# A change to a kernel

A Trainium2 kernel in Tile. Each change is traced through the code before it is run; then its result is given, and at the end why.

## The kernel

This version passes the check below.

~~~python
import math
from contextlib import ExitStack
import concourse.bass as bass
import concourse.tile as tile
from concourse import mybir
from concourse.masks import make_identity
from concourse._compat import with_exitstack
F32 = mybir.dt.float32
BF16 = mybir.dt.bfloat16
AF = mybir.ActivationFunctionType
ALU = mybir.AluOpType
AX = mybir.AxisListType
PSUM = bass.MemoryType.PSUM
DRAM = bass.MemoryType.DRAM
P = 128
BLK = 16
EPS = 1e-5
TINY = 1e-12
DOWN = 1.0 - 2.0**-23
UP = 1.0 + 2.0**-23
STEEP = 0.47 * math.log(2.0)
LEAST = math.log(1.05 * 2.0**22)
SLOW = 1e-20
LONG = 1e30
T = 512
SG = 4
D4 = P // SG
NQ = P // D4
NG = 4
FB = 256
SPLIT = 10
END_Y = 2
PROJECTED = 43
QUIET = 9
ENOUGH = 2.0
MOST = 6.0
TAIL = 12
def blocks(ap):
    return ap.rearrange("p (n b) -> p n b", b=BLK)
def spread(scale, n):
    return scale.unsqueeze(2).to_broadcast([P, n, BLK])
def step_of(nc, pool, v, K, steep, name, bufs=1):
    m = pool.tile([P, K], BF16, tag="qm", name=f"qm_{name}", bufs=bufs)
    nc.scalar.activation(m, v, AF.Abs)
    nc.scalar.activation(m, m, AF.Exp, bias=steep, scale=STEEP)
    return m
def quantize(nc, pool, p_small, x, K, steep, name):
    n = K // BLK
    small = p_small.tile([P, 3, n], F32, tag="ah", name=f"qp_{name}")
    top, sc, rs = small[:, 0, :], small[:, 1, :], small[:, 2, :]
    nc.vector.tensor_reduce(top, blocks(x), AX.X, ALU.max, apply_absolute_value=True)
    nc.vector.tensor_scalar(sc, top, 1.0 / 6.0, TINY, ALU.mult, ALU.max)
    scs = pool.tile([P, n], F32, tag="qs", name=f"qs_{name}")
    nc.vector.tensor_copy(scs, sc)
    nc.vector.reciprocal(rs, sc)
    nc.vector.tensor_scalar(rs, rs, DOWN, None, ALU.mult)
    v = pool.tile([P, K], F32, tag="qv", name=f"qv_{name}")
    nc.vector.tensor_tensor(blocks(v), blocks(x), spread(rs, n), ALU.mult)
    m = step_of(nc, pool, v, K, steep, name, 2)
    nc.gpsimd.tensor_tensor(v, v, m, ALU.add)
    nc.gpsimd.tensor_tensor(v, v, m, ALU.subtract)
    nc.gpsimd.tensor_tensor(blocks(v), blocks(v), spread(scs, n), ALU.mult)
    return v
class Net:
    def __init__(self, tc, ctx, x, W_in, conv_w, conv_b, W_x, A_log, D_param, dt_bias, W_out,
                 w_gate, w_up, w_down, out):
        self.tc, self.nc = tc, tc.nc
        nc = self.nc
        B, L, self.DM = x.shape
        self.x = x.rearrange("b l h -> (b l) h")
        self.out = out.rearrange("b l h -> (b l) h")
        self.DI, self.DS = A_log.shape
        self.FF = w_gate.shape[0]
        self.KM, self.J, self.KF = self.DM // P, self.DI // P, self.FF // P
        self.NS = 2 * self.DS + 1
        self.H0 = conv_w.shape[2] - 1
        self.steps = L // T
        self.n = B * L // T
        self.TT = T // P
        J, DS, DM = self.J, self.DS, self.DM
        dram = ctx.enter_context(tc.tile_pool(name="scratch", bufs=1, space=DRAM))
        self.dpool = ctx.enter_context(tc.tile_pool(name="md", bufs=2, space=DRAM))
        cpool = ctx.enter_context(tc.tile_pool(name="mc", bufs=1))
        self.pool = ctx.enter_context(tc.tile_pool(name="mp", bufs=2))
        self.p_a = ctx.enter_context(tc.tile_pool(name="p_a", bufs=2, space=PSUM))
        self.p_y = ctx.enter_context(tc.tile_pool(name="p_y", bufs=1, space=PSUM))
        self.p_mm = ctx.enter_context(tc.tile_pool(name="p_mm", bufs=3, space=PSUM))
        def scratch(name, shape):
            return dram.tile(shape, F32, tag=name, name=name)
        n = range(self.n)
        self.xnT_d = [scratch(f"xnT{c}", [P, self.KM, T]) for c in n]
        self.xqT_d = [scratch(f"xqT{c}", [P, self.KM, T]) for c in n]
        self.hT_d = [scratch(f"hT{c}", [P, self.KF, T]) for c in n]
        self.r_d = [scratch(f"rd{t}", [P, DM]) for t in range(self.n * self.TT)]
        self.r_seen = set()
        self.pieces = [(f, min(FB, self.FF - f)) for f in range(0, self.FF, FB)]
        self.gu_d = [
            scratch(f"gu{i}", [P, 2, self.KM, w]) for i, (_, w) in enumerate(self.pieces)
        ]
        self.dT_d = scratch("dT", [P, self.KF, DM])
        self.weights_of = (w_gate, w_up, w_down)
        ident = cpool.tile([P, P], F32, tag="ident", name="ident")
        make_identity(nc, ident)
        self.ident = ident
        self.eps = cpool.tile([P, 1], F32, tag="eps", name="eps")
        nc.vector.memset(self.eps, EPS)
        self.steep = cpool.tile([P, 1], F32, tag="steep", name="steep")
        nc.vector.memset(self.steep, LEAST)
        self.Wx = cpool.tile([P, J, self.NS], F32, tag="Wx", name="Wx")
        nc.scalar.dma_start(self.Wx, W_x.rearrange("(j p) n -> p j n", p=P))
        self.Wout = cpool.tile([P, J, DM], F32, tag="Wout", name="Wout")
        nc.scalar.dma_start(self.Wout, W_out.rearrange("(j p) m -> p j m", p=P))
        self.cw = cpool.tile([P, J, self.H0 + 1], F32, tag="cw", name="cw")
        nc.scalar.dma_start(self.cw, conv_w.rearrange("(j p) o c -> p j (o c)", p=P))
        vecs = []
        for name, v in (("cb", conv_b), ("dtb", dt_bias), ("Dp", D_param)):
            vt = cpool.tile([P, J], F32, tag=name, name=name)
            nc.scalar.dma_start(vt, v.rearrange("(j p) -> p j", p=P))
            vecs.append(vt)
        self.cb, self.dtb, Dp = vecs
        self.A = cpool.tile([P, J * NQ, NG], F32, tag="A", name="A")
        self.state = cpool.tile([P, J * NQ, NG], F32, tag="state", name="state")
        A_all = self.pool.tile([P, J * NQ, DS], F32, tag="z", name="A_all", bufs=1)
        for s in range(SG):
            rows = slice(s * D4, (s + 1) * D4)
            nc.scalar.dma_start(A_all[rows], A_log.rearrange("(g d) n -> d g n", d=D4))
            nc.scalar.activation(
                self.A[rows],
                A_all[rows].rearrange("d g (q s) -> d g q s", s=SG)[:, :, :, s],
                AF.Exp,
            )
        nc.vector.tensor_scalar(self.A, self.A, -1.0, -SLOW, ALU.mult, ALU.min)
        self.long = cpool.tile([P, NQ // 2], F32, tag="long", name="long")
        nc.vector.memset(self.long, LONG)
        self.over = cpool.tile([P, J, self.H0], F32, tag="over", name="over")
        self.summed = cpool.tile([P, D4], F32, tag="summed", name="summed")
        nc.vector.tensor_tensor(self.summed, ident[:, :D4], ident[:, D4 : 2 * D4], ALU.add)
        for s in range(2, SG):
            nc.vector.tensor_tensor(
                self.summed, self.summed, ident[:, s * D4 : (s + 1) * D4], ALU.add
            )
        self.Dd = cpool.tile([P, J, P], F32, tag="Dd", name="Dd")
        for j in range(J):
            nc.vector.tensor_scalar(self.Dd[:, j, :], ident, Dp[:, j : j + 1], None, ALU.mult)
        self.Win_v = W_in.rearrange("(k p) n -> p k n", p=P)
    def transposed(self, pp, src, n, name):
        nc = self.nc
        st = pp.tile([P, 8, P], F32, tag="st", name=f"st_{name}")
        for k0 in range(0, n, 4):
            kn = min(4, n - k0)
            pt = self.p_mm.tile([P, 4, P], F32, tag="mm", name=f"pt_{name}_{k0}")
            for k in range(kn):
                nc.tensor.transpose(pt[:, k, :], src[:, (k0 + k) * P : (k0 + k + 1) * P], self.ident)
            nc.scalar.copy(st[:, k0 : k0 + kn, :], pt[:, :kn, :])
        return st
    def prepare_gate_up(self, pp, g, r0):
        nc = self.nc
        w = self.weights_of[g]
        rn = min(2, self.KF - r0)
        wt = pp.tile([P, 2, self.DM], F32, tag="wt", name=f"wt_{g}_{r0}")
        nc.sync.dma_start(
            wt[:, :rn, :], w[r0 * P : (r0 + rn) * P, :].rearrange("(r p) k -> p r k", p=P)
        )
        flat = wt[:, :rn, :].rearrange("p r k -> p (r k)")
        wq = quantize(nc, pp, self.p_a, flat, rn * self.DM, self.steep, f"w{g}_{r0}")
        st = self.transposed(pp, wq, rn * self.KM, f"{g}_{r0}")
        for r in range(rn):
            f, o = divmod((r0 + r) * P, FB)
            nc.sync.dma_start(
                self.gu_d[f][:, g, :, o : o + P], st[:, r * self.KM : (r + 1) * self.KM, :]
            )
    def prepare_down(self, pp, r, k0):
        nc = self.nc
        kn = min(8, self.KF - k0)
        wt = pp.tile([P, 2 * self.DM], F32, tag="wt", name=f"wt_d_{r}_{k0}")
        nc.sync.dma_start(
            wt[:, : kn * P], self.weights_of[2][r * P : (r + 1) * P, k0 * P : (k0 + kn) * P]
        )
        wq = quantize(nc, pp, self.p_a, wt[:, : kn * P], kn * P, self.steep, f"wd_{r}_{k0}")
        st = self.transposed(pp, wq, kn, f"d_{r}_{k0}")
        nc.sync.dma_start(self.dT_d[:, k0 : k0 + kn, r * P : (r + 1) * P], st[:, :kn, :])
    def normalize(self, pp, c, half):
        nc = self.nc
        G = self.TT // 2
        H = self.DM
        name = f"{c}_{half}"
        t0 = c * T + half * G * P
        xg = pp.tile([P, G, H], F32, tag="wt", name=f"xg_{name}")
        nc.sync.dma_start(xg, self.x[t0 : t0 + G * P, :].rearrange("(i p) h -> p i h", p=P))
        stats = pp.tile([P, G, 6], F32, tag="stat", name=f"stat_{name}")
        mv = pp.tile([P, G, 2], F32, tag="mv", name=f"mv_{name}")
        for i in range(G):
            nc.vector.bn_stats(stats[:, i, :], xg[:, i, :])
            nc.vector.bn_aggr(mv[:, i, :], stats[:, i, :])
        var = mv[:, :, 1]
        rstd = pp.tile([P, G], F32, tag="rstd", name=f"rstd_{name}")
        nc.scalar.activation(rstd, var, AF.Sqrt, bias=self.eps)
        nc.vector.reciprocal(rstd, rstd)
        err = pp.tile([P, G], F32, tag="err", name=f"err_{name}")
        nc.vector.tensor_tensor(err, rstd, rstd, ALU.mult)
        nc.vector.scalar_tensor_tensor(err, var, EPS, err, ALU.add, ALU.mult)
        nc.vector.tensor_scalar(err, err, -0.5, 1.5, ALU.mult, ALU.add)
        nc.vector.tensor_tensor(rstd, rstd, err, ALU.mult)
        xn = pp.tile([P, G, H], F32, tag="wa", name=f"xn_{name}")
        for i in range(G):
            nc.vector.tensor_scalar(
                xn[:, i, :], xg[:, i, :], mv[:, i, 0:1], rstd[:, i : i + 1],
                ALU.subtract, ALU.mult,
            )
        flat = xn.rearrange("p i h -> p (i h)")
        xq = quantize(nc, pp, self.p_a, flat, G * H, self.steep, f"x{name}")
        for src, dst in ((flat, self.xnT_d), (xq, self.xqT_d)):
            st = self.transposed(pp, src, G * self.KM, f"{dst[c].name}_{half}")
            for i in range(G):
                o = (half * G + i) * P
                nc.sync.dma_start(
                    dst[c][:, :, o : o + P], st[:, i * self.KM : (i + 1) * self.KM, :]
                )
    def later(self, n, work, bank=None, key=None, act=0.0):
        self.due.setdefault(self.now + n, []).append((work, bank, key, act))
        if not self.timed:
            self.issue()
    def issue(self):
        used, kept = 0.0, []
        while self.due.get(self.now):
            item = work, bank, key, act = self.due[self.now].pop(0)
            if key in [i[2] for i in kept] or (act and used >= ENOUGH and self.timed):
                kept.append(item)
                continue
            used += act
            work()
            for b in bank or ():
                b[1] = False
        self.due.pop(self.now, None)
        if kept:
            self.due[self.now + 1] = kept + self.due.get(self.now + 1, [])
        if not self.timed and self.due:
            self.now = min(self.due)
            self.issue()
    def bank(self, shape, name):
        assert self.room()
        b = [self.p_mm.tile(shape, F32, tag="mm", name=name), True]
        self.banks.append(b)
        return b
    def room(self, whose=None):
        return whose in self.partly or len(self.banks) < 3 or not self.banks[-3][1]
    def part(self, whose, us):
        self.partly.add(whose)
        yield us
        self.partly.remove(whose)
    def begin(self, c):
        nc = self.nc
        s = Step()
        s.c, s.first, s.last = c, c % self.steps == 0, c % self.steps == self.steps - 1
        s.xT = self.pool.tile([P, self.KM, T], F32, tag="xT", name=f"xT_{c}", bufs=1)
        nc.sync.dma_start(s.xT, self.xnT_d[c])
        s.xc = self.pool.tile([P, self.J, T], F32, tag="xc", name=f"xc_{c}", bufs=1)
        s.z, s.xz_d, s.dd_d, s.reps = {}, [None] * self.J, [None] * self.J, [None] * self.J
        s.B, s.C, s.active, s.convolved = [None] * NG, [None] * NG, 0, 0
        s.carry = [None] * self.J
        return s
    def weights(self, s, j, off, name):
        w = self.pool.tile([P, self.KM, P], F32, tag="w", name=f"w{name}_{s.c}_{j}", bufs=3)
        self.nc.sync.dma_start(w, self.Win_v[:, :, off + j * P : off + (j + 1) * P])
        return w
    def project_x(self, s, j, w):
        nc, c, H0 = self.nc, s.c, self.H0
        b = self.bank([P, T], f"px_{c}_{j}")
        px = b[0]
        for k in range(self.KM):
            nc.tensor.matmul(
                px, w[:, k, :], s.xT[:, k, :], start=(k == 0), stop=(k == self.KM - 1)
            )
        def convolve():
            ca = s.xc[:, j, :]
            nc.scalar.activation(
                ca, px, AF.Identity, bias=self.cb[:, j : j + 1], scale=self.cw[:, j, H0 : H0 + 1]
            )
            taps = []
            for k in range(H0):
                if k % 2 == 0:
                    tile_ = self.pool.tile([P, 2, T], F32, tag="dd", name=f"taps_{c}_{j}_{k}")
                taps.append(tile_[:, k % 2, :])
                nc.scalar.activation(taps[k], px, AF.Copy, scale=self.cw[:, j, k : k + 1])
            def add():
                over = self.over[:, j, :]
                tt = nc.gpsimd.tensor_tensor
                for k in range(H0):
                    tt(ca[:, H0 - k :], ca[:, H0 - k :], taps[k][:, : T - H0 + k], ALU.add)
                if not s.first:
                    tt(ca[:, :H0], ca[:, :H0], over, ALU.add)
                if not s.last:
                    nc.gpsimd.tensor_copy(over, taps[0][:, T - H0 :])
                    for k in range(1, H0):
                        tt(over[:, : H0 - k], over[:, : H0 - k], taps[k][:, T - H0 + k :], ALU.add)
                s.convolved += 1
            self.later(1, add, key="a")
        self.later(1, convolve, [b], "a", 2.8)
    def project_z(self, s, j, w):
        nc, c = self.nc, s.c
        h, i = divmod(j, 2)
        b = self.bank([P, T], f"pz_{c}_{j}")
        for k in range(self.KM):
            nc.tensor.matmul(
                b[0], w[:, k, :], s.xT[:, k, :], start=(k == 0), stop=(k == self.KM - 1)
            )
        def copy():
            if i == 0:
                s.z[h] = self.pool.tile([P, 2, T], F32, tag="z", name=f"z_{c}_{h}", bufs=1)
            nc.scalar.copy(s.z[h][:, i, :], b[0])
        self.later(1, copy, [b], "a", 0.6)
    def silus(self, s, h):
        nc = self.nc
        if s.convolved < 2 * (h + 1):
            self.later(1, lambda: self.silus(s, h), None, "a", 4.7)
            return
        xs, z = s.xc[:, 2 * h : 2 * h + 2, :], s.z[h]
        nc.scalar.activation(xs, xs, AF.Silu)
        nc.scalar.activation(z, z, AF.Silu)
        def store():
            for i, j in enumerate((2 * h, 2 * h + 1)):
                d = self.dpool.tile([P, 2, T], F32, tag=f"xz{j}", name=f"xz_{s.c}_{j}")
                nc.sync.dma_start(d[:, 0, :], s.xc[:, j, :])
                nc.sync.dma_start(d[:, 1, :], z[:, i, :])
                s.xz_d[j] = d
        s.active += 1
        self.later(1, store, key="a")
    def parameters(self, s):
        nc, c = self.nc, s.c
        b = self.bank([P, T], f"ps_{c}")
        ps = b[0]
        for j in range(self.J):
            nc.tensor.matmul(
                ps[: self.NS, :], self.Wx[:, j, :], s.xc[:, j, :],
                start=(j == 0), stop=(j == self.J - 1),
            )
            if j == 3:
                yield from self.part("ahead", 3.5)
        def store():
            ssm = self.pool.tile([P, T], F32, tag="row", name=f"ssm_{c}", bufs=1)
            nc.scalar.copy(ssm[: self.NS, :], ps[: self.NS, :])
            s.ssm_d = self.dpool.tile([self.NS, T], F32, tag="ssm_d", name=f"ssm_d_{c}")
            nc.sync.dma_start(s.ssm_d, ssm[: self.NS, :])
        def row():
            s.row = self.pool.tile([P, T], F32, tag="row", name=f"row_{c}", bufs=1)
            nc.sync.dma_start(
                s.row, s.ssm_d[2 * self.DS : self.NS, :].to_broadcast([P, T])
            )
        self.later(1, store, [b], "a", 0.6)
        self.later(2, row, key="a")
        for h in range(self.J // 2):
            self.later(4 + 3 * h, lambda h=h: self.steps_of(s, h), None, "a", 4.0)
    def fetch_bc(self, s, name, q):
        t = self.pool.tile([P, T], F32, tag=f"{name}{q}", name=f"{name}{q}_{s.c}", bufs=1)
        for i in range(SG):
            r = (self.DS if name == "C" else 0) + q * SG + i
            self.nc.sync.dma_start(
                t[i * D4 : (i + 1) * D4, :], s.ssm_d[r : r + 1, :].to_broadcast([D4, T])
            )
        (s.C if name == "C" else s.B)[q] = t
    def steps_of(self, s, h):
        nc, c = self.nc, s.c
        dds = []
        for j in (2 * h, 2 * h + 1):
            dd = self.pool.tile([P, 2, T], F32, tag="dd", name=f"dd_{c}_{j}")
            nc.scalar.activation(dd[:, 0, :], s.row, AF.Softplus, bias=self.dtb[:, j : j + 1])
            dds.append(dd)
        def rest():
            for j, dd in zip((2 * h, 2 * h + 1), dds):
                nc.gpsimd.tensor_tensor(dd[:, 1, :], dd[:, 0, :], s.xc[:, j, :], ALU.mult)
                d = self.dpool.tile([P, 2, T], F32, tag=f"ddd{j}", name=f"ddd_{c}_{j}")
                nc.sync.dma_start(d, dd)
                s.dd_d[j] = d
        self.later(1, rest, key="a")
    def fetch(self, s, j, n):
        if n == 0:
            s.reps[j] = self.pool.tile([P, NQ, 2, T], F32, tag="rep", name=f"rep_{s.c}_{j}")
        self.nc.sync.dma_start(
            s.reps[j][n * D4 : (n + 1) * D4], s.dd_d[j].rearrange("(g d) o t -> d g o t", d=D4)
        )
    def separate(self, s, j):
        nc = self.nc
        if not s.first:
            v = s.carry[j] = self.pool.tile(
                [P, NQ // 2, NG], F32, tag="carry", name=f"carry_{s.c}_{j}"
            )
            for i in range(NQ // 2):
                nc.scalar.activation(
                    v[:, i, :], self.A[:, j * NQ + 2 * i + 1, :], AF.Exp,
                    scale=s.reps[j][:, 2 * i + 1, 0, 0:1],
                )
        nc.scalar.copy(s.reps[j][:, 1::2, 0, 0], self.long)
    def ahead(self, s):
        ws = [self.weights(s, 0, 0, "x"), self.weights(s, 0, self.DI, "z"),
              self.weights(s, 1, 0, "x")]
        yield 0.0
        for j in range(self.J):
            self.project_x(s, j, ws[0])
            if j + 1 < self.J:
                ws.append(self.weights(s, j + 1, self.DI, "z"))
            yield 3.5
            self.project_z(s, j, ws[1])
            del ws[:2]
            if j + 2 < self.J:
                ws.append(self.weights(s, j + 2, 0, "x"))
            if j % 2:
                self.later(3, lambda h=j // 2: self.silus(s, h), None, "a", 4.7)
            yield 3.5
        while s.active < self.J // 2:
            yield 0.0
        yield from self.parameters(s)
        yield 3.5
    def make_u(self, s, j, q, h):
        u = self.pool.tile([P, 2, T], F32, tag="u", name=f"u_{s.c}_{j}_{q}_{h}", bufs=3)
        self.nc.gpsimd.tensor_tensor(
            u, s.reps[j][:, h : h + 2, 1, :], s.B[q].unsqueeze(1).to_broadcast([P, 2, T]), ALU.mult
        )
        self.us.append(u)
    def make_a(self, s, j, q, h):
        nc = self.nc
        if q == h == 0:
            self.separate(s, j)
        ah = self.p_a.tile([P, 2, T], F32, tag="ah", name=f"ah_{s.c}_{j}_{q}_{h}")
        for i in range(2):
            g = j * NQ + h + i
            nc.scalar.activation(
                ah[:, i, :], s.reps[j][:, h + i, 0, :], AF.Exp, scale=self.A[:, g, q : q + 1]
            )
        if not s.first:
            first = self.us[len(self.ahs)][:, 1, 0:1]
            nc.scalar.activation(
                first, self.state[:, j * NQ + h + 1, q : q + 1], AF.Identity, bias=first,
                scale=s.carry[j][:, h // 2, q : q + 1],
            )
        self.ahs.append(ah)
    def scan(self, s, j, q, h):
        nc = self.nc
        ah, u = self.ahs.pop(0), self.us.pop(0)
        g = j * NQ + h
        a = ah.rearrange("p i t -> p (i t)")
        nc.vector.tensor_tensor_scan(
            a, a, u.rearrange("p i t -> p (i t)"),
            0.0 if s.first else self.state[:, g, q : q + 1], ALU.mult, ALU.add,
        )
        if not s.last:
            nc.vector.tensor_copy(self.state[:, g : g + 2, q], ah[:, :, T - 1])
        hc = self.pool.tile([P, 2, T], F32, tag="hc", name=f"hc_{s.c}_{j}_{q}_{h}", bufs=4)
        nc.vector.tensor_tensor(hc, ah, s.C[q].unsqueeze(1).to_broadcast([P, 2, T]), ALU.mult)
        s.hcs.append(hc)
    def sum_states(self, s, j, q):
        nc, c = self.nc, s.c
        hcs = [s.hcs.pop(0) for _ in range(2)]
        if q == 0:
            s.py = self.p_y.tile([P, T], F32, tag="py", name=f"py_{c}_{j}")
            nc.tensor.matmul(s.py, self.Dd[:, j, :], s.xcr, start=True, stop=False)
        for i in range(NQ):
            nc.tensor.matmul(
                s.py[i * D4 : (i + 1) * D4, :], self.summed, hcs[i // 2][:, i % 2, :],
                start=False, stop=(q == NG - 1),
            )
        if q == 0 and j + 1 < self.J:
            self.later(1, lambda: self.fetch_x(s, j + 1))
        if q == NG - 1:
            self.later(1, lambda: self.gate(s, j))
    def fetch_x(self, s, j):
        s.xcr = self.pool.tile([P, T], F32, tag="xcr", name=f"xcr_{s.c}_{j}", bufs=1)
        self.nc.sync.dma_start(s.xcr, s.xz_d[j][:, 0, :])
    def fetch_z(self, s, j):
        s.zr = self.pool.tile([P, T], F32, tag="zr", name=f"zr_{s.c}_{j}", bufs=1)
        self.nc.sync.dma_start(s.zr, s.xz_d[j][:, 1, :])
    def gate(self, s, j):
        if j == 0:
            s.y = self.pool.tile([P, self.J, T], F32, tag="y", name=f"y_{s.c}", bufs=1)
        self.nc.vector.tensor_tensor(s.y[:, j, :], s.py, s.zr, ALU.mult)
        if j + 1 < self.J:
            self.later(1, lambda: self.fetch_z(s, j + 1))
    def rest(self, pool, t):
        seen = t in self.r_seen
        r = pool.tile([P, self.DM], F32, tag="r", name=f"r_{t}_{seen}")
        self.nc.sync.dma_start(r, self.r_d[t] if seen else self.x[t * P : (t + 1) * P, :])
        return r
    def add(self, t, r, b):
        nc = self.nc
        tok = slice(t * P, (t + 1) * P)
        seen = t in self.r_seen
        self.r_seen.add(t)
        self.later(1, lambda: nc.vector.tensor_tensor(r, r, b[0], ALU.add), [b], t)
        self.later(2, lambda: nc.sync.dma_start(self.out[tok, :] if seen else self.r_d[t], r), key=t)
    def finish(self, s):
        nc = self.nc
        rs = [self.rest(self.pool, s.c * self.TT)]
        yield 0.0
        for i in range(self.TT):
            t = s.c * self.TT + i
            if i:
                rs.append(self.rest(self.pool, t))
            b = self.bank([P, self.DM], f"po_{t}")
            for j in range(self.J):
                nc.tensor.matmul(
                    b[0], s.y[:, j, i * P : (i + 1) * P], self.Wout[:, j, :],
                    start=(j == 0), stop=(j == self.J - 1),
                )
                if j == 3:
                    yield from self.part("finish", 3.6)
            self.add(t, rs[i], b)
            yield 3.6
    def gate_up(self, fp, chunks):
        nc = self.nc
        order = [(c, n) for c in chunks for n in range(len(self.pieces))]
        xq = {}
        loads = []
        full, stored = [], []
        def load_x(c, pair):
            xq[pair] = fp.tile([P, self.KM, T // 2], F32, tag=f"xq{pair}", name=f"xq_{c}_{pair}",
                               bufs=1)
            nc.sync.dma_start(xq[pair], self.xqT_d[c][:, :, pair * T // 2 : (pair + 1) * T // 2])
        def load(c, n, g):
            w = fp.tile(
                [P, self.KM, self.pieces[n][1]], F32, tag="gu", name=f"w{'gu'[g]}_{c}_{n}", bufs=3
            )
            nc.sync.dma_start(w, self.gu_d[n][:, g])
            loads.append(w)
        def matmuls(c, n, w, g, pair):
            width = self.pieces[n][1]
            b = self.bank([P, 2, width], f"p{'gu'[g]}_{c}_{n}_{pair}")
            for i in range(2):
                for k in range(self.KM):
                    nc.tensor.matmul(
                        b[0][:, i, :], xq[pair][:, k, i * P : (i + 1) * P], w[:, k, :],
                        start=(k == 0), stop=(k == self.KM - 1),
                    )
            return b
        def silus(c, n, h, pg):
            h.append(fp.tile(
                [P, self.TT, self.pieces[n][1]], F32, tag="h", name=f"h_{c}_{n}", bufs=3
            ))
            for pair in range(2):
                nc.scalar.activation(h[0][:, 2 * pair : 2 * pair + 2, :], pg[pair][0], AF.Silu)
        def times(h, pair, b):
            rows = h[0][:, 2 * pair : 2 * pair + 2, :]
            nc.vector.tensor_tensor(rows, rows, b[0], ALU.mult)
        def scales(c, n, h, pu):
            K = self.TT * self.pieces[n][1]
            blk = K // BLK
            flat = h[0].rearrange("p i f -> p (i f)")
            top, up = pu[:, 0, :blk], pu[:, 1, :blk]
            nc.vector.tensor_reduce(top, blocks(flat), AX.X, ALU.max, apply_absolute_value=True)
            sc = fp.tile([P, blk], F32, tag="sc", name=f"sc_{c}_{n}")
            nc.vector.tensor_scalar(sc, top, 1.0 / 6.0, TINY, ALU.mult, ALU.max)
            nc.vector.tensor_scalar(up, sc, UP, None, ALU.mult)
            nc.vector.reciprocal(top, up)
            v = flat
            m = []
            tt = nc.gpsimd.tensor_tensor
            nc.vector.tensor_tensor(blocks(v), blocks(flat), spread(top, blk), ALU.mult)
            self.later(1, lambda: m.append(step_of(nc, fp, v, K, self.steep, f"{c}_{n}")), None, "g", 2.1)
            self.later(2, lambda: tt(v, v, m[0], ALU.add), key="g")
            self.later(3, lambda: tt(v, v, m[0], ALU.subtract), key="g")
            self.later(4, lambda: tt(blocks(v), blocks(v), spread(sc, blk), ALU.mult), key="g")
            self.later(4, lambda: full.append((c, n, v)), key="g")
        def put(c, n, hq):
            width = self.pieces[n][1]
            hv = hq.rearrange("p (i f) -> p i f", f=width)
            stored.append(n)
            st = fp.tile([P, FB // P, T], F32, tag="hT", name=f"hT_{c}_{n}", bufs=1)
            k0 = self.pieces[n][0] // P
            nb = width // P
            for d in range(nb):
                b = self.bank([P, T], f"pth_{c}_{n}_{d}")
                for i in range(self.TT):
                    nc.tensor.transpose(
                        b[0][:, i * P : (i + 1) * P], hv[:, i, d * P : (d + 1) * P], self.ident
                    )
                self.later(1, lambda d=d, b=b: nc.scalar.copy(st[:, d, :], b[0]), [b], "g", 0.6)
                if d == nb - 1:
                    self.later(2, lambda: nc.sync.dma_start(
                        self.hT_d[c][:, k0 : k0 + nb, :], st[:, :nb, :]
                    ), key="g")
                yield 0.6
        for pair in range(2):
            load_x(order[0][0], pair)
        load(*order[0], 0)
        for i, (c, n) in enumerate(order):
            while i - len(stored) == 3:
                if full:
                    yield from put(*full.pop(0))
                else:
                    yield 0.0
            load(c, n, 1)
            wg, wu = loads[0], loads[1]
            if i + 1 < len(order):
                load(*order[i + 1], 0)
            pg, h = [], []
            for pair in range(2):
                pg.append(matmuls(c, n, wg, 0, pair))
                self.hold = pair == 0
                if pair:
                    self.later(
                        1, lambda c=c, n=n, h=h, pg=pg: silus(c, n, h, pg), pg, "g", 3.8
                    )
                yield 3.6 * self.pieces[n][1] / FB
            if full:
                yield from put(*full.pop(0))
            for pair in range(2):
                while not self.room():
                    yield 0.0
                b = matmuls(c, n, wu, 1, pair)
                if pair == 0:
                    self.later(1, lambda h=h, b=b: times(h, 0, b), [b], "g")
                else:
                    self.later(1, lambda h=h, b=b: times(h, 1, b), None, "g")
                    self.later(1, lambda c=c, n=n, h=h, b=b: scales(c, n, h, b[0]), [b], "g")
                if n == len(self.pieces) - 1 and i + 1 < len(order):
                    load_x(order[i + 1][0], pair)
                yield 3.6 * self.pieces[n][1] / FB
            del loads[:2]
            if full and n == len(self.pieces) - 1:
                yield from put(*full.pop(0))
        while full or self.due:
            if full:
                yield from put(*full.pop(0))
            else:
                yield 0.0
    def downs(self, fp, dT, tiles):
        nc = self.nc
        hs = []
        def load(t):
            c, i = divmod(t, self.TT)
            h = fp.tile([P, self.KF, P], F32, tag="hTr", name=f"hTr_{t}")
            nc.sync.dma_start(h, self.hT_d[c][:, :, i * P : (i + 1) * P])
            hs.append(h)
        load(tiles[0])
        for i, t in enumerate(tiles):
            if i + 1 < len(tiles):
                load(tiles[i + 1])
            h = hs.pop(0)
            r = self.rest(fp, t)
            b = self.bank([P, self.DM], f"pod_{t}")
            for k in range(self.KF):
                nc.tensor.matmul(
                    b[0], h[:, k, :], dT[:, k, :], start=(k == 0), stop=(k == self.KF - 1)
                )
                if k in (3, 7):
                    yield from self.part("other", 3.6)
            self.add(t, r, b)
            yield 2.8
    def run(self):
        tc, nc, n = self.tc, self.nc, self.n
        KF = self.KF
        self.due, self.now, self.timed, self.banks, self.hold = {}, 0, False, [], False
        self.partly = set()
        self.us, self.ahs, self.step = [], [], {}
        with tc.tile_pool(name="prep", bufs=2) as pp:
            for half in range(2):
                self.normalize(pp, 0, half)
            s = self.step[0] = self.begin(0)
            first = self.ahead(s)
            work = [lambda g=g, r=r: self.prepare_gate_up(pp, g, r)
                    for r in range(0, KF, 2) for g in range(2)]
            work += [lambda r=r, k=k: self.prepare_down(pp, r, k)
                     for r in range(self.KM) for k in range(0, KF, 8)]
            work += [lambda c=c, h=h: self.normalize(pp, c, h)
                     for c in range(1, n) for h in range(2)]
            for w in work:
                w()
                next(first, None)
            for _ in first:
                pass
            for q in range(NG):
                self.fetch_bc(s, "B", q)
                self.fetch_bc(s, "C", q)
            for i in range(SG):
                self.fetch(s, 0, i)
            self.fetch_x(s, 0)
        self.timed = True
        pairs = [(c, j, q, h) for c in range(n) for j in range(self.J) for q in range(NG)
                 for h in range(0, NQ, 2)]
        per = len(pairs) // n
        costs = [sum(14.4 * w / FB + 0.6 * (w // P) for _, w in self.pieces) * n, 10.0 * n * self.TT]
        with ExitStack() as ffn:
            fp = ffn.enter_context(tc.tile_pool(name="ff", bufs=2))
            with tc.manual_schedule():
                self.make_u(s, *pairs[0][1:])
                self.make_u(s, *pairs[1][1:])
                self.make_a(s, *pairs[0][1:])
                self.sweep(pairs, range(SPLIT * per), self.gate_up(fp, range(n)), costs[0])
        with ExitStack() as ffn:
            fp = ffn.enter_context(tc.tile_pool(name="fd", bufs=2))
            dT = fp.tile([P, KF, self.DM], F32, tag="dT", name="dT", bufs=1)
            nc.sync.dma_start(dT, self.dT_d)
            tiles = [c * self.TT + i for c in [*range(SPLIT, n), *range(SPLIT)]
                     for i in range(self.TT)]
            with tc.manual_schedule():
                self.sweep(
                    pairs, range(SPLIT * per, n * per), self.downs(fp, dT, tiles), costs[1]
                )
                last = self.step[n - 1]
                self.sum_states(last, self.J - 1, NG - 1)
                self.advance()
                self.advance()
                for _ in self.finish(last):
                    self.advance()
                while self.due:
                    self.advance()
    def advance(self):
        self.issue()
        self.now += 1
    def sweep(self, pairs, now, others, cost):
        per = len(pairs) // self.n
        sums = NG * self.J * 1.1 + self.J * 0.9
        left = cost + len(now) // per * (29.0 + 64.0 + sums)
        slots = len(now) - TAIL
        credit = 0.0
        for g in now:
            c, j, q, h = pairs[g]
            s, k = self.step[c], g % per
            if k == 0:
                s.hcs = []
                if c + 1 < self.n:
                    self.step[c + 1] = self.begin(c + 1)
                ends = self.finish(self.step[c - 1]) if c else iter([0.0])
                next(ends)
                nexts = self.ahead(self.step[c + 1]) if c + 1 < self.n else iter(())
                put = ended = 0.0
            self.fetches(c, k)
            if g + 2 < len(pairs):
                self.make_u(self.step[pairs[g + 2][0]], *pairs[g + 2][1:])
            if g + 1 < len(pairs):
                self.make_a(self.step[pairs[g + 1][0]], *pairs[g + 1][1:])
            self.scan(s, j, q, h)
            self.issue()
            done = left
            credit = min(credit + max(left, 0.0) / max(slots, 1), MOST)
            slots -= 1
            summed = h == 0 and g
            if summed:
                pc, pj, pq, _ = pairs[g - 1]
                left -= 1.1 if pq else 2.0
                if pq == NG - 1:
                    self.sum_states(self.step[pc], pj, pq)
            if k == QUIET - 5 and c + 1 < self.n:
                next(nexts)
            if k == QUIET:
                assert next(ends, None) is None
            due = 29.0 * (k - END_Y + 1) / (QUIET - END_Y) if END_Y <= k < QUIET and c else 0.0
            while left > done - credit or ended < due:
                if self.hold or "other" in self.partly:
                    of, d = others, "other"
                elif END_Y <= k < QUIET and c:
                    of, d = ends, "finish"
                elif k >= QUIET and put < 64.0 * (k - QUIET + 1) / (PROJECTED - QUIET):
                    of, d = nexts, "ahead"
                else:
                    of, d = others, "other"
                if not self.room(d):
                    break
                d = next(of, 0.0)
                if of is ends:
                    ended += d
                if d == 0.0 and of is nexts:
                    d = next(others, 0.0) if self.room("other") else 0.0
                elif of is nexts:
                    put += d
                left -= d
                if d == 0.0:
                    break
            credit -= done - left
            if summed and pq < NG - 1:
                self.sum_states(self.step[pc], pj, pq)
            self.now += 1
        more = True
        while more:
            if self.room("other"):
                more = next(others, None) is not None
            self.advance()
    def fetches(self, c, k):
        s, nxt = self.step[c], self.step.get(c + 1)
        j, i = k // 8 + 1, k % 8
        if i < SG:
            if j < self.J:
                self.fetch(s, j, i)
            elif nxt is not None:
                self.fetch(nxt, 0, i)
        if k == 0 and c:
            self.fetch_bc(s, "C", NG - 1)
        if k == END_Y:
            self.fetch_z(s, 0)
        if nxt is not None and j == self.J:
            if i == 4:
                self.fetch_x(nxt, 0)
            if i % 2:
                self.fetch_bc(nxt, "B", i // 2)
            elif i:
                self.fetch_bc(nxt, "C", i // 2 - 1)
class Step:
    pass
@with_exitstack
def mamba_ffn_kernel(
    ctx: ExitStack,
    tc: tile.TileContext,
    x: bass.AP,
    W_in: bass.AP,
    conv_w: bass.AP,
    conv_b: bass.AP,
    W_x: bass.AP,
    A_log: bass.AP,
    D_param: bass.AP,
    dt_bias: bass.AP,
    W_out: bass.AP,
    w_gate: bass.AP,
    w_up: bass.AP,
    w_down: bass.AP,
    out: bass.AP,
):
    Net(
        tc, ctx, x, W_in, conv_w, conv_b, W_x, A_log, D_param, dt_bias, W_out, w_gate, w_up,
        w_down, out,
    ).run()
_INS = [
    "L0_attn_x", "L0_attn_W_in", "L0_attn_conv_w", "L0_attn_conv_b", "L0_attn_W_x",
    "L0_attn_A_log", "L0_attn_D_param", "L0_attn_dt_bias", "L0_attn_W_out",
    "L0_ffn_w_gate", "L0_ffn_w_up", "L0_ffn_w_down",
]
def kernel(**inputs):
    import numpy as _np
    import concourse.bacc as _bacc
    import concourse.tile as _tile
    from concourse import mybir as _mybir
    from concourse.bass_utils import run_bass_kernel_spmd as _run
    nc = _bacc.Bacc("TRN2", target_bir_lowering=False, num_devices=1)
    arrays, args = {}, []
    for name in _INS:
        a = _np.ascontiguousarray(inputs[name])
        arrays[f"in_{name}_dram"] = a
        args.append(
            nc.dram_tensor(
                f"in_{name}_dram", a.shape, _mybir.dt.from_np(a.dtype), kind="ExternalInput"
            ).ap()
        )
    args.append(
        nc.dram_tensor(
            "out_0_dram", inputs["L0_attn_x"].shape, _mybir.dt.float32, kind="ExternalOutput"
        ).ap()
    )
    with _tile.TileContext(nc) as tc:
        mamba_ffn_kernel(tc, *args)
    r = _run(nc, [arrays], core_ids=[0])
    return r.results[0]["out_0_dram"]
~~~

## The check

Each version is built for the chip and then run in the instruction-level simulator with its race detector on. The run must end, and the outputs must be finite and agree with the reference within bounds. A version can fail by a data race, a semaphore race, a deadlock, NaN or inf, wrong values, a read of memory that it has not written, or a refusal by the build. The simulator fills memory that was never written with NaN and refuses most reads of bytes that still belong to an earlier tile. Tile gives a tile its slot at its first write; tiles of one tag take their slots in the order in which the code first writes them, while other ready work may be reordered; a deadlock over slots is found when the kernel is built.

## Change 1, to the kernel above

~~~diff
--- before.py
+++ after.py
@@ -34,6 +34,7 @@
 QUIET = 9
 ENOUGH = 2.0
 MOST = 6.0
+AGAIN = "again"
 TAIL = 12
 def blocks(ap):
     return ap.rearrange("p (n b) -> p n b", b=BLK)
@@ -117,7 +118,7 @@
             vt = cpool.tile([P, J], F32, tag=name, name=name)
             nc.scalar.dma_start(vt, v.rearrange("(j p) -> p j", p=P))
             vecs.append(vt)
-        self.cb, self.dtb, Dp = vecs
+        self.cb, self.dtb, self.Dp = vecs
         self.A = cpool.tile([P, J * NQ, NG], F32, tag="A", name="A")
         self.state = cpool.tile([P, J * NQ, NG], F32, tag="state", name="state")
         A_all = self.pool.tile([P, J * NQ, DS], F32, tag="z", name="A_all", bufs=1)
@@ -139,9 +140,6 @@
             nc.vector.tensor_tensor(
                 self.summed, self.summed, ident[:, s * D4 : (s + 1) * D4], ALU.add
             )
-        self.Dd = cpool.tile([P, J, P], F32, tag="Dd", name="Dd")
-        for j in range(J):
-            nc.vector.tensor_scalar(self.Dd[:, j, :], ident, Dp[:, j : j + 1], None, ALU.mult)
         self.Win_v = W_in.rearrange("(k p) n -> p k n", p=P)
     def transposed(self, pp, src, n, name):
         nc = self.nc
@@ -227,8 +225,10 @@
             if key in [i[2] for i in kept] or (act and used >= ENOUGH and self.timed):
                 kept.append(item)
                 continue
+            if work() is AGAIN:
+                kept.append(item)
+                continue
             used += act
-            work()
             for b in bank or ():
                 b[1] = False
         self.due.pop(self.now, None)
@@ -256,7 +256,7 @@
         nc.sync.dma_start(s.xT, self.xnT_d[c])
         s.xc = self.pool.tile([P, self.J, T], F32, tag="xc", name=f"xc_{c}", bufs=1)
         s.z, s.xz_d, s.dd_d, s.reps = {}, [None] * self.J, [None] * self.J, [None] * self.J
-        s.B, s.C, s.active, s.convolved = [None] * NG, [None] * NG, 0, 0
+        s.B, s.C, s.active, s.convolved, s.copied, s.stored = [None] * NG, [None] * NG, 0, 0, 0, 0
         s.carry = [None] * self.J
         return s
     def weights(self, s, j, off, name):
@@ -294,7 +294,7 @@
                     for k in range(1, H0):
                         tt(over[:, : H0 - k], over[:, : H0 - k], taps[k][:, T - H0 + k :], ALU.add)
                 s.convolved += 1
-            self.later(1, add, key="a")
+            self.later(1, add, key="c")
         self.later(1, convolve, [b], "a", 2.8)
     def project_z(self, s, j, w):
         nc, c = self.nc, s.c
@@ -305,15 +305,17 @@
                 b[0], w[:, k, :], s.xT[:, k, :], start=(k == 0), stop=(k == self.KM - 1)
             )
         def copy():
+            if i == 0 and s.stored < h:
+                return AGAIN
             if i == 0:
                 s.z[h] = self.pool.tile([P, 2, T], F32, tag="z", name=f"z_{c}_{h}", bufs=1)
             nc.scalar.copy(s.z[h][:, i, :], b[0])
-        self.later(1, copy, [b], "a", 0.6)
+            s.copied += 1
+        self.later(1, copy, [b], "z", 0.6)
     def silus(self, s, h):
         nc = self.nc
-        if s.convolved < 2 * (h + 1):
-            self.later(1, lambda: self.silus(s, h), None, "a", 4.7)
-            return
+        if s.convolved < 2 * (h + 1) or s.copied < 2 * (h + 1):
+            return AGAIN
         xs, z = s.xc[:, 2 * h : 2 * h + 2, :], s.z[h]
         nc.scalar.activation(xs, xs, AF.Silu)
         nc.scalar.activation(z, z, AF.Silu)
@@ -323,6 +325,7 @@
                 nc.sync.dma_start(d[:, 0, :], s.xc[:, j, :])
                 nc.sync.dma_start(d[:, 1, :], z[:, i, :])
                 s.xz_d[j] = d
+            s.stored += 1
         s.active += 1
         self.later(1, store, key="a")
     def parameters(self, s):
@@ -452,28 +455,26 @@
         hcs = [s.hcs.pop(0) for _ in range(2)]
         if q == 0:
             s.py = self.p_y.tile([P, T], F32, tag="py", name=f"py_{c}_{j}")
-            nc.tensor.matmul(s.py, self.Dd[:, j, :], s.xcr, start=True, stop=False)
         for i in range(NQ):
             nc.tensor.matmul(
                 s.py[i * D4 : (i + 1) * D4, :], self.summed, hcs[i // 2][:, i % 2, :],
-                start=False, stop=(q == NG - 1),
-            )
-        if q == 0 and j + 1 < self.J:
-            self.later(1, lambda: self.fetch_x(s, j + 1))
+                start=(q == 0), stop=(q == NG - 1),
+            )
         if q == NG - 1:
             self.later(1, lambda: self.gate(s, j))
-    def fetch_x(self, s, j):
-        s.xcr = self.pool.tile([P, T], F32, tag="xcr", name=f"xcr_{s.c}_{j}", bufs=1)
-        self.nc.sync.dma_start(s.xcr, s.xz_d[j][:, 0, :])
-    def fetch_z(self, s, j):
-        s.zr = self.pool.tile([P, T], F32, tag="zr", name=f"zr_{s.c}_{j}", bufs=1)
-        self.nc.sync.dma_start(s.zr, s.xz_d[j][:, 1, :])
+    def fetch_xz(self, s, j):
+        for i, name in enumerate("xz"):
+            v = self.pool.tile([P, T], F32, tag=f"{name}r", name=f"{name}r_{s.c}_{j}", bufs=1)
+            self.nc.sync.dma_start(v, s.xz_d[j][:, i, :])
+            setattr(s, f"{name}r", v)
     def gate(self, s, j):
         if j == 0:
             s.y = self.pool.tile([P, self.J, T], F32, tag="y", name=f"y_{s.c}", bufs=1)
-        self.nc.vector.tensor_tensor(s.y[:, j, :], s.py, s.zr, ALU.mult)
+        v = self.nc.vector
+        v.scalar_tensor_tensor(s.py, s.xr, self.Dp[:, j : j + 1], s.py, ALU.mult, ALU.add)
+        v.tensor_tensor(s.y[:, j, :], s.py, s.zr, ALU.mult)
         if j + 1 < self.J:
-            self.later(1, lambda: self.fetch_z(s, j + 1))
+            self.later(1, lambda: self.fetch_xz(s, j + 1))
     def rest(self, pool, t):
         seen = t in self.r_seen
         r = pool.tile([P, self.DM], F32, tag="r", name=f"r_{t}_{seen}")
@@ -548,16 +549,17 @@
             sc = fp.tile([P, blk], F32, tag="sc", name=f"sc_{c}_{n}")
             nc.vector.tensor_scalar(sc, top, 1.0 / 6.0, TINY, ALU.mult, ALU.max)
             nc.vector.tensor_scalar(up, sc, UP, None, ALU.mult)
-            nc.vector.reciprocal(top, up)
+            rs = fp.tile([P, blk], F32, tag="rs", name=f"rs_{c}_{n}")
+            nc.vector.reciprocal(rs, up)
             v = flat
             m = []
             tt = nc.gpsimd.tensor_tensor
-            nc.vector.tensor_tensor(blocks(v), blocks(flat), spread(top, blk), ALU.mult)
-            self.later(1, lambda: m.append(step_of(nc, fp, v, K, self.steep, f"{c}_{n}")), None, "g", 2.1)
-            self.later(2, lambda: tt(v, v, m[0], ALU.add), key="g")
-            self.later(3, lambda: tt(v, v, m[0], ALU.subtract), key="g")
-            self.later(4, lambda: tt(blocks(v), blocks(v), spread(sc, blk), ALU.mult), key="g")
-            self.later(4, lambda: full.append((c, n, v)), key="g")
+            self.later(1, lambda: tt(blocks(v), blocks(flat), spread(rs, blk), ALU.mult), key="g")
+            self.later(2, lambda: m.append(step_of(nc, fp, v, K, self.steep, f"{c}_{n}")), None, "g", 2.1)
+            self.later(3, lambda: tt(v, v, m[0], ALU.add), key="g")
+            self.later(4, lambda: tt(v, v, m[0], ALU.subtract), key="g")
+            self.later(5, lambda: tt(blocks(v), blocks(v), spread(sc, blk), ALU.mult), key="g")
+            self.later(5, lambda: full.append((c, n, v)), key="g")
         def put(c, n, hq):
             width = self.pieces[n][1]
             hv = hq.rearrange("p (i f) -> p i f", f=width)
@@ -671,7 +673,6 @@
                 self.fetch_bc(s, "C", q)
             for i in range(SG):
                 self.fetch(s, 0, i)
-            self.fetch_x(s, 0)
         self.timed = True
         pairs = [(c, j, q, h) for c in range(n) for j in range(self.J) for q in range(NG)
                  for h in range(0, NQ, 2)]
@@ -707,7 +708,7 @@
         self.now += 1
     def sweep(self, pairs, now, others, cost):
         per = len(pairs) // self.n
-        sums = NG * self.J * 1.1 + self.J * 0.9
+        sums = NG * self.J * 1.1
         left = cost + len(now) // per * (29.0 + 64.0 + sums)
         slots = len(now) - TAIL
         credit = 0.0
@@ -735,7 +736,7 @@
             summed = h == 0 and g
             if summed:
                 pc, pj, pq, _ = pairs[g - 1]
-                left -= 1.1 if pq else 2.0
+                left -= 1.1
                 if pq == NG - 1:
                     self.sum_states(self.step[pc], pj, pq)
             if k == QUIET - 5 and c + 1 < self.n:
@@ -784,10 +785,8 @@
         if k == 0 and c:
             self.fetch_bc(s, "C", NG - 1)
         if k == END_Y:
-            self.fetch_z(s, 0)
+            self.fetch_xz(s, 0)
         if nxt is not None and j == self.J:
-            if i == 4:
-                self.fetch_x(nxt, 0)
             if i % 2:
                 self.fetch_bc(nxt, "B", i // 2)
             elif i:
~~~

### Trace

1. The diff, in order.
- `AGAIN = "again"`; `Dp` becomes `self.Dp` ([P, J], pool "mc"). Tile `Dd` and its building loop go.
- `issue` calls `work()` first, and keeps the item on AGAIN.
- `Step` gains `copied` and `stored`.
- `add` in `convolve` moves from key "a" to "c"; `copy` in `project_z` moves to key "z", with a guard on `s.stored < h`.
- `silus` returns AGAIN instead of requeueing itself; `store` counts `stored`.
- `sum_states` drops the `Dd` matmul; `start=(q == 0)` on the four summing matmuls.
- `fetch_x` and `fetch_z` become `fetch_xz` (tags "xr", "zr", bufs=1). `gate` adds D*x by a VectorE operation in place on `s.py`.
- `scales`: reciprocal goes to new SBUF tile `rs` (bufs 2), the first multiply moves to gpsimd at +1, and the rest shift to +2..+5.
- `sums`, `left`, `fetches` and the prep call are adjusted.

2. PSUM bits for `py`. Does each `start=(q == 0)` clear another's partial? P=128, SG=4 gives D4=32, NQ=4. Matmul i writes `s.py[i * D4 : (i + 1) * D4, :]`: partitions 0-31, 32-63, 64-95, 96-127. The Trainium skill's PSUM page limits a first matmul's clearing to the bank times the 32-partition quadrants written. So q=0, i=1 clears quadrant 1 only, and quadrant 0 keeps its bits. At q=1..3 every quadrant accumulates. All 512 columns are written at q=0, so no byte of `py` is unwritten at the gate.

3. The gate operand rules. `scalar_tensor_tensor(s.py, s.xr, self.Dp[:, j : j + 1], s.py, ALU.mult, ALU.add)`: output fp32 in PSUM, in0 in SBUF, in1 in PSUM, scalar [P,1] fp32. That is one PSUM tensor input, allowed, and a 4-byte PSUM write, allowed. Value: xr*D + py, then times zr. This equals the old diagonal matmul plus sum. The in-place form uses the same elements for input and output. The next VectorE read of `s.py` is a tracked dependency, so Tile puts the wait in.

4. Does the next `py` start before the gate? J=8 (64 pairs per chunk: 8*4*2). For j=0, q=3 is summed at k=8; the gate is due at k=9; j=1, q=0 is summed at k=10. Item key is None, act 0, and items of key None are kept only when they carry act or return AGAIN; none do. The gate is issued on time. For j=7 the sum is at the next chunk's k=0, the gate at k=1, and the next `py` at k=2, after `issue`. One slot suffices.

5. Who writes xr and zr? `fetch_xz(s, 0)` at k=2 runs after the previous chunk's gate at k=1, so the single slots are released by traced readers. For j=1, gate 0 at k=9 queues `fetch_xz` for k=10, needed at k=17. `s.xz_d[0]` is set by `store` in the previous chunk (or in prep for c=0). For DRAM tag `xz{j}`, chunk c+1's store comes after chunk c-1's last fetch, which lies in chunk c-1. The removed `fetch_x` calls leave no use of `xcr`.

6. `issue` while untimed. Could AGAIN recurse without end? In prep, `later` drains at once: convolve, then add, then copy, then silus, then store. At j=0 the copy sees stored 0, h 0. After z1, copied=2 and convolved=2, so silus 0 runs and stored=1. At j=2, h=1: 1 < 1 is false. Through j=7, silus 3 sees 8 and 8. No AGAIN arises. Nested `issue` moves `self.now`, but the outer loop rereads it. `s.stored += 1` stands outside the `for`, so it adds one per pair.

7. Timed: can the new keys lock each other? silus h needs adds (key "c", act 0, never blocked by "a") and copies (key "z"). Copy 2h needs store h-1, which is key "a". If silus h sat in the queue when silus h-1 ran, `kept` would place silus h before store h-1, and neither would move. That needs silus h-1 to be late by about the spacing of two j. Spacing: the cap 64/34 = 1.88 units per step against 14 units, so about 7 steps; silus is due 3 steps after its z. Only ACT budget delays it, about one large item per step. Large items per chunk are about 16 of key "a" and roughly 19 of "g", against 64 steps, so a delay of seven is not indicated. Closed by spacing, not by a guard.

8. The taps. Tag "dd" has two slots and convolve takes both (H0=3, k=0 and 2). Convolve j+1 ahead of add j would ask for slots whose readers come later. Convolve is due about every 3.7 steps, and add runs the next step; key "c" is never kept. Two convolves in one list is the hazard. An AGAIN silus holds convolves behind it, but it waits on items already due two steps earlier, so the hold is short.

9. The z tile, bufs=1. Copy 2h+2 makes a new tile only after `stored >= h+1`, so the store's DMA reads are traced first. A held copy keeps its bank True (`continue` skips the release), and `room` then stops further banks; the store does not need a bank.

10. `scales`. `reciprocal(rs, up)` reads PSUM and writes SBUF; gpsimd reads h, `rs` and `sc`, all SBUF. The bank is released after `scales`, and no later work reads it. `rs` is read at +1. "qm" has one slot: `step_of` at +2, subtract at +4, the same distance as before, with FIFO order under key "g". `m[0]` exists before add, because a kept `step_of` holds key "g".

11. `sc` has two slots and is now read at +5. Tightest pieces: 256, 128 (apparently FF=1408), 256. From scales i to scales i+2 is about 25 units at about 4.2 per step, six steps. At equal time the multiply was queued earlier, so it goes first. The margin is thin, since saved credit up to 6 could shorten the gap, but it holds on this estimate. "h" with three slots is guarded by `i - len(stored) == 3`.

12. Space: `Dd` (4 KiB) goes, `rs` adds 512 bytes per partition; no growth.

13. Weighing. Numerics, bits and operands close. The remaining risk is a slot or queue lock from steps 7, 8 and 11, which depends on pacing. The riskiest new access is the in-place `s.py` write on the single `py` slot, closed by `self.later(1, lambda: self.gate(s, j))` landing one step before the next q=0 sum. The forecast is a pass, with a deadlock as the likeliest failure.

Verdict before the run: it passes the check (chance of passing: 77 in 100).

### Result

The version passed the check.

## Why change 1 passed

A near version deadlocked:

~~~text
DeadlockException: Deadlock detected!
Tile z_7_2_15500 (needed by I-15501, InstTensorCopy from kernel.py::307) is waiting for a slot of tag 'z' of pool 'mp' (bufs=1); all of that tag's slots are held by z_7_1_15277.
Tile pu_10_2_1_15518 (needed by I-15519, InstMatmult from kernel.py::523) is waiting for a slot of tag 'mm' of pool 'p_mm' (bufs=3); all of that tag's slots are held by pth_10_0_1_15455, px_7_5_15511, pz_7_4_15448.
If the tiles on a line above must be live at the same time, raise bufs= for their tag or give some of them another tag.
  line 838, in kernel: with _tile.TileContext(nc) as tc:
~~~

From that version to this one:

~~~diff
--- before.py
+++ after.py
@@ -35,4 +35,5 @@
 ENOUGH = 2.0
 MOST = 6.0
+AGAIN = "again"
 TAIL = 12
 def blocks(ap):
@@ -225,6 +226,8 @@
                 kept.append(item)
                 continue
+            if work() is AGAIN:
+                kept.append(item)
+                continue
             used += act
-            work()
             for b in bank or ():
                 b[1] = False
@@ -254,5 +257,5 @@
         s.xc = self.pool.tile([P, self.J, T], F32, tag="xc", name=f"xc_{c}", bufs=1)
         s.z, s.xz_d, s.dd_d, s.reps = {}, [None] * self.J, [None] * self.J, [None] * self.J
-        s.B, s.C, s.active, s.convolved = [None] * NG, [None] * NG, 0, 0
+        s.B, s.C, s.active, s.convolved, s.copied, s.stored = [None] * NG, [None] * NG, 0, 0, 0, 0
         s.carry = [None] * self.J
         return s
@@ -292,5 +295,5 @@
                         tt(over[:, : H0 - k], over[:, : H0 - k], taps[k][:, T - H0 + k :], ALU.add)
                 s.convolved += 1
-            self.later(1, add, key="a")
+            self.later(1, add, key="c")
         self.later(1, convolve, [b], "a", 2.8)
     def project_z(self, s, j, w):
@@ -303,13 +306,15 @@
             )
         def copy():
+            if i == 0 and s.stored < h:
+                return AGAIN
             if i == 0:
                 s.z[h] = self.pool.tile([P, 2, T], F32, tag="z", name=f"z_{c}_{h}", bufs=1)
             nc.scalar.copy(s.z[h][:, i, :], b[0])
-        self.later(1, copy, [b], "a", 0.6)
+            s.copied += 1
+        self.later(1, copy, [b], "z", 0.6)
     def silus(self, s, h):
         nc = self.nc
-        if s.convolved < 2 * (h + 1):
-            self.later(1, lambda: self.silus(s, h), None, "a", 4.7)
-            return
+        if s.convolved < 2 * (h + 1) or s.copied < 2 * (h + 1):
+            return AGAIN
         xs, z = s.xc[:, 2 * h : 2 * h + 2, :], s.z[h]
         nc.scalar.activation(xs, xs, AF.Silu)
@@ -321,4 +326,5 @@
                 nc.sync.dma_start(d[:, 1, :], z[:, i, :])
                 s.xz_d[j] = d
+            s.stored += 1
         s.active += 1
         self.later(1, store, key="a")
~~~

The easiest place to break was tag "z", which has bufs=1. `copy` for an even j makes a new z tile, while the previous one is still needed by `silus` and by the DMA in `store`.

In the near version a `silus` that came too early called `self.later(1, lambda: self.silus(s, h), None, "a", 4.7)`. That appended it behind work already due at the next step, and so could let a `copy` pass it. The message fits: z_7_2, needed by I-15501, waits for the only slot, held by z_7_1. The holder's missing reader is not named; likely it is `silus` 1 or its `store`, written later. pu_10_2_1 waits on tag 'mm', whose slots include pz_7_4, the bank that the stuck copy should read.

In this version `if i == 0 and s.stored < h: return AGAIN` lets z_7_2 be made only after both z halves of z_7_1 have their DMA reads written. `if work() is AGAIN:` keeps the item and skips the bank release, so `room` still counts that bank as held. A retained `silus` now stays ahead of later "a" work. Keys "c" and "z" keep the adds and copies it needs from being stuck behind it. These rules come from the code and the message. The simulator pass settles nothing about the chip.

The trace in hindsight. Step 9 decided it: `stored >= h+1` before copy 2h+2 is exactly the guard the near deadlock lacked.

Step 7 is correct about the opposite lock, `silus` h kept ahead of store h-1, but closes it by spacing; the pass shows only that it did not arise in this build. Step 8's hazard is likewise closed by pacing: kept items go in front of the next step's list, so a kept convolve would precede the earlier add.

Step 11 rests on a guess ("apparently FF=1408") and on "about 4.2 per step", and steps 4 and 12 on J=8; those shapes are not printed. Step 13 names the `s.py` write as riskiest, yet the near run points to the z slot. The result settles that no slot deadlock arises with the tested shapes.

To carry over. When a hand-written queue defers work on a tile from a tag with bufs=1, check that the next tile's first write is held until every reader of the old tile has been written, and that the held item cannot block those readers through a shared key.
